# A change to a kernel

A Trainium2 kernel in raw Bass for eight cores. Each change is traced through the code before it is run; then its result is given, and at the end why.

## The inputs

From the reference program:

~~~python
kernel_name = 'mk_seq_preln_d1_jaxref_2048_b43df5'
~~~

The reference program's inputs, by name, type and shape, before any split over the cores:

~~~text
L0_attn_x: float32 [4, 4096, 2048]
L0_attn_Wq: float32 [2048, 2048]
L0_attn_bq: float32 [2048]
L0_attn_Wk: float32 [2048, 2048]
L0_attn_bk: float32 [2048]
L0_attn_Wv: float32 [2048, 2048]
L0_attn_bv: float32 [2048]
L0_attn_Wo: float32 [2048, 2048]
L0_attn_bo: float32 [2048]
L0_ffn_w_gate: float32 [8192, 2048]
L0_ffn_w_up: float32 [8192, 2048]
L0_ffn_w_down: float32 [2048, 8192]
~~~

## The kernel

This version passes the check below. Parts that the changes do not touch are left out, as marked.

~~~python
import numpy as np
from contextlib import ExitStack
import concourse.bass as bass
import concourse.mybir as mybir
from concourse.bass_utils import run_bass_kernel_spmd
F32 = mybir.dt.float32
BF16 = mybir.dt.bfloat16
FP8 = mybir.dt.float8e4
I32 = mybir.dt.int32
AF = mybir.ActivationFunctionType
ALU = mybir.AluOpType
AX = mybir.AxisListType
D = 2048
S = 4096
NH = 16
DH = 128
DF = 8192
OWN = 2048
NIC = D // 128
NW_OWN = OWN // 512
NW_KV = S // 512
NKB = S // 128
TWO_PI = 2.0 * np.pi
CH = float(np.round(TWO_PI * 2 ** 11) * 2.0 ** -11)
CM = float(np.round((TWO_PI - CH) * 2 ** 25) * 2.0 ** -25)
CL = float(np.round((TWO_PI - CH - CM) * 2 ** 39) * 2.0 ** -39)
CR = float(np.float32(TWO_PI - CH - CM - CL))
IH = float(np.float32(1.0 / TWO_PI))
IL = float(np.float32(1.0 / TWO_PI - IH))
PH = float(np.float32(np.pi / 2))
PM2 = float(np.float32(np.pi / 2 - PH))
PL2 = float(np.float32(np.pi / 2 - PH - PM2))
PIM = float(np.nextafter(np.float32(np.pi), np.float32(0.0)))
MAGIC = float(3 * 2 ** 51)
RND = float(3 * 2 ** 22)
SCALE = float(np.float32(1.0 / np.sqrt(128.0)))
class _RInst:
    __slots__ = ("incs",)
    def __init__(self):
        self.incs = []
    def then_inc(self, sem, val=1):
        self.incs.append((sem, val))
        return self
class Rec:
    FUSE = ("tensor_tensor", "tensor_scalar", "scalar_tensor_tensor", "tensor_copy",
            "tensor_reduce", "reciprocal", "memset", "activation")
    def __init__(self, name):
        self.name = name
        self.ops = []
        self.seen = {}
    def _op(self, meth, *a, **k):
        inst = _RInst()
        self.ops.append((meth, a, k, inst))
        return inst
    def __getattr__(self, meth):
        if meth.startswith("_") or meth in ("name", "ops", "seen", "replay"):
            raise AttributeError(meth)
        return lambda *a, **k: self._op(meth, *a, **k)
# ... lines 59 to 78 left out
    def __init__(self, h, name):
        self.h = h
        self.name = name
        self.v = 0
    def inc(self, inst, n=1):
        inst.then_inc(self.h, n)
        self.v += n
        return self.v
def build_program(upto=99):
    nc = bass.Bass("TRN2", target_bir_lowering=False)
    d_xkv = nc.dram_tensor("xkv", [S, D], F32, kind="ExternalInput")
    d_WqT = nc.dram_tensor("WqT", [D, D], F32, kind="ExternalInput")
    d_WkT = nc.dram_tensor("WkT", [D, D], F32, kind="ExternalInput")
    d_WvT = nc.dram_tensor("WvT", [D, D], F32, kind="ExternalInput")
    d_WoT = nc.dram_tensor("WoT", [D, D], F32, kind="ExternalInput")
    d_bqT = nc.dram_tensor("bqT", [128, NH], F32, kind="ExternalInput")
    d_bkT = nc.dram_tensor("bkT", [128, NH], F32, kind="ExternalInput")
    d_bqS = nc.dram_tensor("bqS", [128, NH], F32, kind="ExternalInput")
    d_bkS = nc.dram_tensor("bkS", [128, NH], F32, kind="ExternalInput")
    d_bvb = nc.dram_tensor("bvb", [128, D], F32, kind="ExternalInput")
    d_bob = nc.dram_tensor("bob", [128, D], F32, kind="ExternalInput")
    d_wgT = nc.dram_tensor("wgT", [D, DF], F32, kind="ExternalInput")
    d_wuT = nc.dram_tensor("wuT", [D, DF], F32, kind="ExternalInput")
    d_wdT = nc.dram_tensor("wdT", [DF, D], F32, kind="ExternalInput")
    d_qpos = nc.dram_tensor("qpos", [1, OWN], F32, kind="ExternalInput")
    d_pos = nc.dram_tensor("pos", [1, NKB + 128], F32, kind="ExternalInput")
    d_kpos = nc.dram_tensor("kpos", [128, NKB], F32, kind="ExternalInput")
    d_jcol = nc.dram_tensor("jcol", [128, 1], F32, kind="ExternalInput")
    d_sgn = nc.dram_tensor("sgn", [128, 1], F32, kind="ExternalInput")
    d_ident = nc.dram_tensor("ident", [128, 128], F32, kind="ExternalInput")
    d_out = nc.dram_tensor("out", [OWN, D], F32, kind="ExternalOutput")
    d_xlnkv = nc.dram_tensor("xlnkv", [S, D], BF16)
    d_qT = nc.dram_tensor("qTd", [D, OWN], BF16)
    d_kT = nc.dram_tensor("kTd", [D, S], BF16)
    d_v = nc.dram_tensor("vd", [NH, 128, NKB, 128], BF16)
    d_x1 = nc.dram_tensor("x1d", [OWN, D], F32)
    d_xint = nc.dram_tensor("xintd", [OWN, D], BF16)
    d_h = nc.dram_tensor("hd", [NW_OWN, DF // 512, 128, 2048], F32)
    d_w0 = nc.dram_tensor("w0d", [16, 128, 1024], FP8)
    d_wdt = nc.dram_tensor("wdtd", [4, 8, 128, 4096], FP8)
    Y = Rec("sync")
    T = Rec("tensor")
    V = Rec("vector")
    Sc = Rec("scalar")
    G = Rec("gpsimd")
    RECS = [Y, T, V, Sc, G]
    st = ExitStack()
    sems = []
    def mksem(name):
        s = Sem(st.enter_context(nc.semaphore(name)), name)
        sems.append(s)
        return s
    sT = mksem("sT")
    sV = mksem("sV")
    sS = mksem("sS")
    sG = mksem("sG")
    dm = {n: mksem("d_" + n) for n in
          ["misc", "x0", "x1", "xt0", "xt1", "w0", "st0", "st1", "q0", "q1",
           "kv0", "kv1", "c0", "c1", "h0", "h1", "o0", "o1", "p0", "p1",
           "g0", "g1", "u0", "u1", "dd0", "dd1", "wr0", "wr1", "wr2", "tn0",
           "tn1", "wa0", "wa1", "wb0", "wb1", "gx0", "gx1", "gs0", "gs1", "gi",
           "W0", "W1", "W2", "xl0", "xl1", "xl2", "ls0", "ls1", "bv", "bv1", "bv2", "kv2", "kv3", "tw", "ts", "wg0", "wg1", "wg2", "wg3", "l0", "l1", "l2", "hs0", "hs1", "hs2", "wd0", "wd1", "wd2", "wd3",
           "xi0", "xi1", "xi2", "xi3", "ob0", "ob1", "ob2", "ob3", "vs0", "vs1", "vs2", "vs3",
           "r0", "r1", "r2"] + [f"t{w}" for w in range(8)]}
    def wait(rec, *toks):
        for sem, val in toks:
            if val > rec.seen.get(sem.name, 0):
                rec.seen[sem.name] = val
                rec.wait_ge(sem.h, val)
    def barrier_all():
        for r in RECS:
            wait(r, *[(s, s.v) for s in sems])
    sb = lambda name, shape, dt: st.enter_context(nc.sbuf_tensor(name, shape, dt))
# ... lines 152 to 163 left out
    sbA = lambda name, shape, dt: pA.enter_context(nc.sbuf_tensor(name, shape, dt))
# ... lines 165 to 170 left out
    sb01 = lambda name, shape, dt: p01.enter_context(nc.sbuf_tensor(name, shape, dt))
    g_sel = sb01("g_sel", [128, 143], BF16)
# ... lines 173 to 183 left out
    big = [st.enter_context(nc.psum_tensor(f"big{i}", [128, 1024], F32)) for i in range(2)]
    pb = [big[i // 2][:, (i % 2) * 512:(i % 2 + 1) * 512] for i in range(4)]
    pb += [st.enter_context(nc.psum_tensor(f"pb{i}", [128, 512], F32))[:] for i in (4, 5)]
    prel = [(sT, 0)] * 8
    def vop(meth, *a, **k):
        wait(V, (sV, sV.v))
        return sV.inc(getattr(V, meth)(*a, **k))
    def sop(meth, *a, **k):
        wait(Sc, (sS, sS.v))
        return sS.inc(getattr(Sc, meth)(*a, **k))
    def gop(meth, *a, **k):
        wait(G, (sG, sG.v))
        return sG.inc(getattr(G, meth)(*a, **k))
    def top(meth, *a, **k):
        return sT.inc(getattr(T, meth)(*a, **k))
    gop("memset", g_ones_row[:], 1.0)
# ... lines 200 to 217 left out
    def kv_of(n):
        if n <= LAST3:
            b = (n % 3) * 6144
            return kvR[:, b:b + 3072], kvR[:, b + 3072:b + 6144], n % 3
        b = ((n - LAST3 - 1) % 2) * 8192
        return kvR[:, b:b + 4096], kvR[:, b + 4096:b + 8192], 3 + (n - LAST3 - 1) % 2
    def load_head(n):
# ... lines 225 to 236 left out
        W = 1024 * (t + 1)
# ... lines 238 to 243 left out
    with ExitStack() as p1:
        sb1 = lambda name, shape, dt: p1.enter_context(nc.sbuf_tensor(name, shape, dt))
        banks = pb + [p1.enter_context(nc.psum_tensor(f"p1b{i}", [128, 512], F32))[:]
# ... lines 247 to 252 left out
        vo = [sb1(f"p1_vo{i}", [128, 512], BF16)[:] for i in range(2)]
# ... lines 254 to 264 left out
        NEARLY = 28
        xslot = [b % 3 if b < NEARLY else b % 2 for b in range(NKB)]
        lslot = [b % 2 if b < NEARLY else 0 for b in range(NKB)]
        def x_load(b):
            xsem[xslot[b]].inc(Sc.dma_start(xb[xslot[b]], d_xkv.ap()[b * 128:(b + 1) * 128, :]),
                               16)
        def x_load_after(b):
            later = [c for c in range(b + 1, NKB) if xslot[c] == xslot[b]]
            if later:
                x_load(later[0])
# ... lines 275 to 282 left out
        def bv_load(g, *frees):
            wait(Y, *frees)
            bvsem[g].inc(Y.dma_start(bvbuf[g], d_bvb.ap()[:, g * 512:(g + 1) * 512]), 16)
            return (bvsem[g], bvsem[g].v)
# ... lines 287 to 290 left out
        KQ = [(k, g) for k in ("k", "q") for g in range(8)]
        WV = [W0f, W1f, W2f, W1f]
        WSRC = {"v": d_WvT, "k": d_WkT, "q": d_WqT}
# ... lines 294 to 299 left out
        def W_load(u, *frees):
            wait(G, *frees)
            cw = 512 if u[0] == "v" else 256
            for part in range(4):
                src = WSRC[u[0]].ap()[part * 512:(part + 1) * 512,
                                      u[1] * cw:(u[1] + 1) * cw].rearrange(
                    "(c p) o -> p c o", p=128)
                dst = wbuf[u][:, part * 4 * cw:(part + 1) * 4 * cw].rearrange(
                    "p (c o) -> p c o", c=4)
                wsm[u].inc(G.dma_start(dst, src), 16)
            wtok[u] = (wsm[u], wsm[u].v)
# ... lines 311 to 316 left out
        wait(T, (sV, sV.v), memtok)
        top("matmul", banks[7][:, 0:1], g_ones_row[:], g_c127[:], start=True, stop=True)
        wait(T, misctok)
        top("matmul", banks[6][:, 0:128], g_ones_row[:], qposr, start=True, stop=True)
        wait(V, (sT, sT.v), misctok)
        vop("tensor_copy", g_rec127[:], banks[7][:, 0:1])
# ... lines 323 to 331 left out
        def ln_stats(b):
            sl = xslot[b]
            st3 = lnS[:, (b % 3) * 32:(b % 3 + 1) * 32]
            wait(V, (xsem[sl], xsem[sl].v))
            for i in range(4):
                sV.inc(V.bn_stats(st3[:, i * 6:(i + 1) * 6], xb[sl][:, i * 512:(i + 1) * 512]))
            vop("bn_aggr", st3[:, 24:26], st3[:, 0:24])
            vop("tensor_scalar", st3[:, 26:27], st3[:, 25:26], 1e-5, None, ALU.add)
            wait(Sc, (sV, sV.v))
            sop("activation", st3[:, 27:28], st3[:, 26:27], AF.Ln)
            sop("activation", st3[:, 28:29], st3[:, 27:28], AF.Exp, bias=0.0, scale=-0.5)
            return (sS, sS.v)
        def ln_norm(b, rtok):
            sl = xslot[b]
            so = lslot[b]
            st3 = lnS[:, (b % 3) * 32:(b % 3 + 1) * 32]
            wait(V, rtok)
            vop("scalar_tensor_tensor", st3[:, 29:30], st3[:, 24:25], -1.0, st3[:, 28:29],
                ALU.mult, ALU.mult)
# ... lines 351 to 359 left out
        def turn(b):
            so = lslot[b]
            x3 = xT[b // 4][:].rearrange("p (c t) -> p c t", c=NIC)
            toks = []
            wait(T, lntok[b], identtok)
            for half in range(2):
# ... lines 366 to 373 left out
                if half == 0:
                    wait(Sc, (sT, sT.v), *x7free[b // 4])
                    sS.inc(Sc.activation(dst, src, AF.Identity))
                    toks.append((sS, sS.v))
                else:
                    wait(V, (sT, sT.v), *x7free[b // 4])
                    sV.inc(V.tensor_copy(dst, src))
                    toks.append((sV, sV.v))
                tfree[half] = toks[-1]
            lfree[so] = (sT, sT.v)
            xttok[b] = toks
        x7free = {w: [] for w in range(NW_KV)}
        vsem = [dm["vs0"], dm["vs1"], dm["vs2"], dm["vs3"]]
        vfree = [None] * 4
        nbank = [0]
        nvo = [0]
        vlast = {}
        def v_unit(b, g):
# ... lines 392 to 395 left out
            wait(T, wtok[("v", g)], *xttok[b], bankfree[bk])
            for ic in range(NIC):
                m = T.matmul(banks[bk], xT[w][:, ic * 512 + (b % 4) * 128:
                                              ic * 512 + (b % 4 + 1) * 128],
                             wb[:, ic * 512:(ic + 1) * 512],
                             start=(ic == 0), stop=(ic == NIC - 1))
            sT.inc(m)
            vlast[g] = (sT, sT.v)
            e = nvo[0] % (4 if g < 2 else 2)
            nvo[0] += 1
            wait(V, (sT, sT.v), bvtok[g])
            if vfree[e]:
                wait(V, vfree[e])
            sV.inc(V.tensor_tensor(vo[e], banks[bk], bvbuf[g], ALU.add))
            bankfree[bk] = (sV, sV.v)
            wait(Y, (sV, sV.v))
            vsem[e].inc(Y.dma_start(
                d_v.ap()[g * 4:(g + 1) * 4, :, b, :].rearrange("h p d -> p h d"),
                vo[e].rearrange("p (h d) -> p h d", h=4)), 16)
            vfree[e] = (vsem[e], vsem[e].v)
        for b in range(NKB + 2):
            if b < NKB:
# ... lines 418 to 438 left out
        for mi, (wd, Rr, Cc) in enumerate([(d_wgT, D, DF), (d_wuT, D, DF)]):
            for ti in range(Rr // 128):
                for c in range(Cc // 1024):
                    items.append((mi, wd.ap()[ti * 128:(ti + 1) * 128, c * 1024:(c + 1) * 1024]))
        wsem = [dm["wb0"], dm["wb1"]]
        wfree = [(sV, sV.v)] * 2
        wi = [0]
        wpend = []
        def wa_load():
            k = wi[0]
            if k >= len(items):
                return
            wi[0] += 1
            sl = k % 2
            wait(Y, wfree[sl])
            wsem[sl].inc(Y.dma_start(wat[sl], items[k][1]), 16)
            wpend.append((k, (wsem[sl], wsem[sl].v)))
        def wa_reduce():
            if not wpend:
# ... lines 458 to 477 left out
        def wa_step():
            wa_reduce()
# ... lines 480 to 489 left out
        NT = NKB + 128
        def tables():
# ... lines 492 to 500 left out
            wait(T, tok, bankfree[bk], postok)
            top("matmul", banks[bk][:, 0:1], g_ones_row[:], tsm[0:1, 1:2], start=True, stop=True)
            top("matmul", banks[bk][:, 128:128 + NT], g_ones_row[:], posr, start=True,
                stop=True)
            wait(Sc, (sT, sT.v))
# ... lines 506 to 553 left out
        def table_block(b, which):
            sinP, cosP = ttab[:, NKB:NT], ttab[:, NT + NKB:2 * NT]
            tab, c0 = (Ctab, 0) if which == 0 else (Stab, 64)
            out = tab[:, b * 128:(b + 1) * 128]
            vop("tensor_scalar", out, cosP, tbase[:, c0 + b:c0 + b + 1], None, ALU.mult)
            vop("scalar_tensor_tensor", out, sinP, tbase[:, c0 + 32 + b:c0 + 33 + b], out,
                ALU.mult, ALU.add)
        bvtok[2] = bv_load(2, vfree[2], vfree[3])
        tsteps, tdone, tabq = tables(), [], list(range(NKB))
        for g in (2, 3):
# ... lines 564 to 566 left out
            for b in range(NKB):
                v_unit(b, g)
                wa_step()
                if g == 2:
                    if not tdone and next(tsteps, 1):
                        tdone.append(1)
                    for _ in range(2 if tdone else 0):
                        if tabq:
                            table_block(tabq.pop(0), 0)
                else:
                    table_block(b, 1)
            while g == 2 and tabq:
                table_block(tabq.pop(0), 0)
        vend = (sV, sV.v)
        qs = [W1f[:, i * 512:(i + 1) * 512] for i in range(2)]
        t1 = [W1f[:, 1024 + i * 512:1536 + i * 512] for i in range(2)]
        t2 = W1f[:, 2048:2560]
        ro = [W1f[:, 2560 + i * 256:2816 + i * 256].bitcast(BF16) for i in range(3)]
        sq = [W1f[:, 3328 + i * 256:3584 + i * 256].bitcast(BF16) for i in range(3)]
        ones128 = bvt[:, 256:384]
        nmk, nmq = bvt[:, 0:128], bvt[:, 128:256]
        vop("memset", bvt[:, 0:256], 0.0)
        vop("memset", ones128, 1.0)
        identf = bvt[:, 384:512]
        wait(V, identtok)
        vop("tensor_copy", identf, g_ident[:])
        nmtok = (sV, sV.v)
        pN = banks[7]
        pNfree = [(sV, sV.v)]
        qsfree = [(sV, sV.v)] * 2
        rofree = [[(sV, sV.v)]] * 3
        sqfree = [(sV, sV.v)] * 3
        rsem = [dm["r0"], dm["r1"], dm["r2"]]
        ropeq = []
        sqq = []
        normq = []
        wait(Sc, vend)
        def rope_tail():
            i, kind, h, w, nw, qtok, bk = ropeq.pop(0)
            e, e3 = i % 2, i % 3
            bT, bs = (g_bkT, g_bkS) if kind == "k" else (g_bqT, g_bqS)
            c0 = w * 512 if kind == "k" else w * 1024
            wait(V, qtok)
            sV.inc(V.scalar_tensor_tensor(t1[e], banks[bk], bT[:, h:h + 1],
                                          Ctab[:, c0:c0 + 512], ALU.add, ALU.mult))
            bankfree[bk] = (sV, sV.v)
            vop("scalar_tensor_tensor", t2, qs[e], bs[:, h:h + 1], Stab[:, c0:c0 + 512],
                ALU.add, ALU.mult)
            qsfree[e] = (sV, sV.v)
            wait(V, *rofree[e3])
            vop("tensor_tensor", ro[e3], t1[e], t2, ALU.add)
            rtok = (sV, sV.v)
            wait(Y, rtok)
            dst = d_kT if kind == "k" else d_qT
            rsem[e3].inc(Y.dma_start(
                dst.ap()[h * 128:(h + 1) * 128, w * 512:(w + 1) * 512], ro[e3]), 16)
            sqq.append((i, kind, h, w, nw, rtok, (rsem[e3], rsem[e3].v)))
        def square():
            i, kind, h, w, nw, rtok, dtok = sqq.pop(0)
            e3 = i % 3
            wait(Sc, rtok, sqfree[e3])
            sS.inc(Sc.activation(sq[e3], ro[e3], AF.Square))
            rofree[e3] = [dtok, (sS, sS.v)]
            normq.append((i, kind, h, w, nw, (sS, sS.v)))
        def norm():
            i, kind, h, w, nw, stok = normq.pop(0)
            e3 = i % 3
            wait(T, stok)
            if w == 0:
                wait(T, pNfree[0])
            top("matmul", pN, g_sel[:, 15 - w:143 - w], sq[e3],
                start=(w == 0), stop=(w == nw - 1))
            sqfree[e3] = (sT, sT.v)
            if w == nw - 1:
                wait(V, (sT, sT.v))
                nm = nmk if kind == "k" else nmq
                vop("tensor_reduce", nm[0:16, h:h + 1], pN[0:16, :], AX.X, ALU.max)
                pNfree[0] = (sV, sV.v)
        i = 0
        wlast = {}
        wait(V, vlast[3])
        wait(Sc, vlast[3])
        for gi, u in enumerate(KQ):
            kind, g = u
            wb = wbuf[u]
            nw = NW_KV if kind == "k" else NW_OWN
            if gi + 1 < len(KQ):
                W_load(KQ[gi + 1], vend if gi == 0 else wlast[gi - 1])
            if gi == 10:
                stored = [(s, s.v) for s in rsem + vsem]
            if gi == 12:
                wait(Y, wlast[7], *stored)
                for n in range(3):
                    load_head(n)
            for hh in range(2):
                h = g * 2 + hh
                for w in range(nw):
                    xw = w if kind == "k" else 2 * w
                    bk = nbank[0] % 7
                    nbank[0] += 1
                    wait(T, wtok[u], bankfree[bk])
                    for ic in range(NIC):
                        m = T.matmul(banks[bk], wb[:, ic * 256 + hh * 128:
                                                   ic * 256 + (hh + 1) * 128],
                                     xT[xw][:, ic * 512:(ic + 1) * 512],
                                     start=(ic == 0), stop=(ic == NIC - 1))
                    sT.inc(m)
                    mtok = (sT, sT.v)
                    e = i % 2
                    wait(Sc, mtok, qsfree[e])
                    sS.inc(Sc.activation(qs[e][0:64, :], banks[bk][64:128, :], AF.Identity))
                    sS.inc(Sc.activation(qs[e][64:128, :], banks[bk][0:64, :], AF.Identity))
                    qtok = (sS, sS.v)
                    ropeq.append((i, kind, h, w, nw, qtok, bk))
                    if len(ropeq) > 1:
                        rope_tail()
                    if len(sqq) > 1:
                        square()
                    if len(normq) > 1:
                        norm()
                    wa_step()
                    i += 1
            wlast[gi] = (sT, sT.v)
        while ropeq:
            rope_tail()
        while sqq:
            square()
        while normq:
            norm()
        while wpend:
            wa_reduce()
        wait(T, (sV, sV.v), *[bankfree[b] for b in (3, 4)])
        for j, nm in enumerate((nmk, nmq)):
            sT.inc(T.transpose(banks[3 + j][:, 0:128], nm, identf))
            wait(V, (sT, sT.v))
            vop("tensor_reduce", g_nB[0:16, j:j + 1], banks[3 + j][0:16, 0:16], AX.X, ALU.max)
        wait(Sc, (sV, sV.v))
        sop("activation", g_nB[0:16, 0:2], g_nB[0:16, 0:2], AF.Ln)
        wait(V, (sS, sS.v))
        vop("tensor_tensor", g_nB[0:16, 2:3], g_nB[0:16, 0:1], g_nB[0:16, 1:2], ALU.add)
        wait(Sc, (sV, sV.v))
        sop("activation", g_nB[0:16, 3:4], g_nB[0:16, 2:3], AF.Exp, bias=0.0, scale=0.5)
        wait(V, (sS, sS.v))
        vop("tensor_scalar", g_Bd[0:16, :], g_ident[0:16, 0:16], g_nB[0:16, 3:4], -SCALE,
            ALU.mult, ALU.mult)
        wait(T, (sV, sV.v), bankfree[5])
        top("matmul", banks[5][:, 0:NH], ones128, g_Bd[:], start=True, stop=True)
        wait(V, (sT, sT.v))
        vop("tensor_copy", g_negB[:], banks[5][:, 0:NH])
# ... lines 716 to 719 left out
    NTB = OWN // 128
    with ExitStack() as p2:
        p2l = ExitStack()
        p2r = ExitStack()
        sb2 = lambda name, shape, dt: p2l.enter_context(nc.sbuf_tensor(name, shape, dt))
        sb3 = lambda name, shape, dt: p2r.enter_context(
            nc.sbuf_tensor(name, shape, dt, side="right"))
        sbk = lambda name, shape, dt: p2.enter_context(
            nc.sbuf_tensor(name, shape, dt, side="right"))
        pb67 = [st.enter_context(nc.psum_tensor(f"p2b{i}", [128, 512], F32)) for i in (6, 7)]
# ... lines 730 to 738 left out
        xres = [sb3(f"p2_xr{i}", [128, D], F32) for i in range(2)]
        Wosb = sb3("p2_Wo", [128, NIC * D], BF16)
        ctxT1 = sb3("p2_ctxT1", [128, NH * 512], BF16)
        ctxT = [ctxT0, ctxT1]
        NEB = 4
        LAG = 3
# ... lines 745 to 750 left out
        def wo_load(parts):
            for _ in range(parts):
                if wopart[0] < 16:
                    part = wopart[0]
                    wopart[0] += 1
                    wsem.inc(G.dma_start(Wosb[:, part * D:(part + 1) * D],
                                         d_WoT.ap()[part * 128:(part + 1) * 128, :]), 16)
        dm["misc"].inc(Y.dma_start(g_bob[:], d_bob.ap()), 16)
        bobtok = (dm["misc"], dm["misc"].v)
        def pairs_of(t):
            diag = [(8 * t + j, 8 * t + 4 + j, j * 128) for j in range(4)]
            full = [(2 * i, 2 * i + 1, None) for i in range(4 * t)]
            return [p for i in range(4) for p in (diag[i:i + 1] + full[i:i + 1])] + full[4:]
# ... lines 764 to 775 left out
        xifree = []
        xistored = {}
        lndone = []
        xrtok = {}
# ... lines 780 to 788 left out
            def add_bo():
                if tb not in xrtok:
                    wait(G, tok, bobtok)
                    xrtok[tb] = (sG, gop("tensor_tensor", xres[sl][:], xres[sl][:], g_bob[:],
                                         ALU.add))
            return add_bo
        def ln2(tb):
# ... lines 796 to 800 left out
            def store_x1():
                wait(G, (sV, sV.v))
                x1sem[sl].inc(G.dma_start(d_x1.ap()[tb * 128:(tb + 1) * 128, :], x1[:]), 16)
            def stats(i):
                def f():
                    if i == 0:
                        store_x1()
                    vop("bn_stats", bst[:, i * 6:(i + 1) * 6], x1[:, i * 512:(i + 1) * 512])
                return f
            def aggr():
                vop("bn_aggr", bag[sl][:], bst[:])
                vop("tensor_scalar", rs[sl][:], var, 1e-5, None, ALU.add)
                wait(Sc, (sV, sV.v))
                sop("activation", rs[sl][:], rs[sl][:], AF.Ln)
                sop("activation", rs[sl][:], rs[sl][:], AF.Exp, bias=0.0, scale=-0.5)
            def fmax():
                vop("tensor_reduce", mx, x1[:], AX.X, ALU.max)
            def fmin():
                vop("tensor_reduce", mn, x1[:], AX.X, ALU.min)
            def cols():
                vop("tensor_tensor", a, mx, mean, ALU.subtract)
                vop("tensor_tensor", b, mean, mn, ALU.subtract)
                vop("tensor_tensor", a, a, b, ALU.max)
                wait(V, (sS, sS.v))
                vop("tensor_tensor", a, a, rs[sl][:], ALU.mult)
                vop("tensor_scalar", a, a, 1e-5, None, ALU.max)
                vop("tensor_scalar", g_sxinv[:, tb:tb + 1], a, g_rec127[:], None, ALU.mult)
                vop("reciprocal", b, g_sxinv[:, tb:tb + 1])
                vop("tensor_tensor", s6, rs[sl][:], b, ALU.mult)
                vop("tensor_tensor", s7, mean, s6, ALU.mult)
                vop("tensor_scalar", s7, s7, -1.0, None, ALU.mult)
            def scale():
                if tb < 12:
                    wait(V, (x1sem[sl], x1sem[sl].v))
                    vop("tensor_scalar", x1[:], x1[:], s6, s7, ALU.mult, ALU.add)
                else:
                    wait(Sc, (x1sem[sl], x1sem[sl].v), (sV, sV.v))
                    sop("activation", x1[:], x1[:], AF.Identity, bias=s7, scale=s6)
            def rnd():
                wait(V, *xifree, *([(sS, sS.v)] if tb >= 12 else []))
                vop("tensor_scalar", xib[:], x1[:], RND, -RND, ALU.add, ALU.add)
                x1free[sl] = [(sV, sV.v)]
                wait(G, (sV, sV.v))
                xisem.inc(G.dma_start(d_xint.ap()[tb * 128:(tb + 1) * 128, :], xib[:]), 16)
                xifree[:] = [(xisem, xisem.v)]
                xistored[tb] = (xisem, xisem.v)
            return [stats(0), stats(1), stats(2), stats(3), aggr, fmax, fmin, cols, scale, rnd,
                    lambda: lndone.append(tb)]
        def wo_group(w, g, bank):
            tbl, dmc = g // 4, g % 4
            tb = w * 4 + tbl
            def mm(c):
                def f():
                    if c == NH - 1:
                        wait(T, ctxdone[(w, NH - 1)])
                    if c == 0:
                        wait(T, (wsem, wsem.v), ctxdone[(w, NH - 2)])
                        if bank in wofree:
                            wait(T, wofree[bank])
                    m = T.matmul(WOB[bank],
                                 ctxT[w % 2][:, c * 512 + tbl * 128:c * 512 + (tbl + 1) * 128],
                                 Wosb[:, c * D + dmc * 512:c * D + (dmc + 1) * 512],
                                 start=(c == 0), stop=(c == NH - 1))
                    if c == NH - 1:
                        sT.inc(m)
                        if g == 15:
                            ctxTfree[w % 2] = (sT, sT.v)
                        evac()
                return f
            def evac():
                while dmc == 0 and tb >= 2 and tb - 2 not in lndone:
                    vq.pop(0)()
                if tb not in xrtok:
                    pend.pop(tb)()
                wait(V, (sT, sT.v), xrtok[tb], *(x1free[tb % 2] if dmc == 0 else []))
                vop("tensor_tensor", x1b[tb % 2][:, dmc * 512:(dmc + 1) * 512], WOB[bank],
                    xres[tb % 2][:, dmc * 512:(dmc + 1) * 512], ALU.add)
                wofree[bank] = (sV, sV.v)
                if dmc == 3:
                    xrfree[tb % 2] = (sV, sV.v)
                    vq.extend(ln2(tb))
                    nxt = xr_load(tb + 2)
                    if nxt:
                        pend[tb + 2] = nxt
                        vq.append(nxt)
            return [mm(c) for c in range(NH)]
        WOB = {0: psum_o[:], 1: pb[0], 2: pb[1], 3: pb[2], 4: pb[3]}
# ... lines 888 to 891 left out
        def groups_at(t, h):
            if t == 1:
                return 0 if h < 4 else 1 + (h % 3 == 0)
            return 0 if h == 0 else 1 + (h == NH - 1)
        steps = []
        for n, (t, h) in enumerate(heads):
            pl = pairs_of(t)
            for i, pr in enumerate(pl):
                steps.append((n, t, h, i, len(pl), pr))
        done = []
        epi = []
        def consume(g):
# ... lines 904 to 924 left out
            if i == np_ - 1:
                hdone[n] = (sT, sT.v)
                epi.append((n, t, h, (sT, sT.v)))
        def epilogue():
            n, t, h, tok = epi.pop(0)
# ... lines 930 to 950 left out
        def tern0(j, step):
# ... lines 952 to 963 left out
            else:
# ... lines 965 to 969 left out
                wait(G, (sV, sV.v))
                dm["ts"].inc(G.dma_start(d_w0.ap()[j], two[:]), 16)
                tstok[0] = (dm["ts"], dm["ts"].v)
        for g in range(len(steps) + LAG):
            if g < len(steps):
                n, t, h, i, np_, (ka, kb, c0) = steps[g]
                if t == NW_OWN - 1 and 1 <= h <= 8 and i % 8 in (0, 4, 6):
# ... lines 977 to 982 left out
                if i == 0:
                    fillrate = -(-4 * len(fillq) // (3 * np_))
                bank = big[g % 2]
                wait(T, scfree[g % 2])
# ... lines 987 to 1003 left out
                if c0 is not None:
# ... lines 1005 to 1008 left out
                    etok = (sV, sV.v)
                done.append(etok)
                for _ in range(fillrate):
                    if fillq:
# ... lines 1013 to 1020 left out
            if MEAN0 <= g < MEAN0 + 16:
# ... lines 1022 to 1027 left out
                elif hop == 3:
                    wait(T, mtok)
                    top("matmul", psum_o[0:1, 0:1], col, g_ones_col[:], start=True, stop=True)
                    wait(V, (sT, sT.v))
                    vop("tensor_scalar", tot, psum_o[0:1, 0:1], 1.0 / (D * DF), 1e-5, ALU.mult,
                        ALU.max)
                    mtok = (sV, sV.v)
                elif hop == 6:
                    wait(T, mtok)
                    top("matmul", psum_o[:, 0:1], g_ones_row[:], tot, start=True, stop=True)
                    wait(V, (sT, sT.v))
                    for t_s, f in zip(wstats[mi], (-1.0, 0.5, -0.5)):
                        vop("tensor_scalar", t_s[:], psum_o[:, 0:1], f, None, ALU.mult)
                    wofree[0] = (sV, sV.v)
            if vq and (g >= len(steps) or steps[g][5][2] is None):
                vq.pop(0)()
        wofree.update({b: scfree[0] for b in (1, 2)})
        wofree.update({b: scfree[1] for b in (3, 4)})
        attn = [(s, s.v) for s in (sT, sS, sV)] + [tstok[0]]
        p2l.close()
        pA.close()
        NFW = DF // 512
        NTOK = OWN // 128
        pbx = pb + [p[:] for p in pb67]
        p4 = st.enter_context(ExitStack())
        sb4 = lambda name, shape, dt: p4.enter_context(nc.sbuf_tensor(name, shape, dt))
        ones128 = sb4("p4_ones", [128, 128], F32)
        identf = sb4("p4_identf", [128, 128], F32)
        diag = [sb4(f"p4_diag{i}", [128, 128], F32) for i in range(4)]
        hacc = sb4("p4_hacc", [128, OWN], F32)
        colg = sb4("p4_colg", [128, NTOK], F32)
        colu = sb4("p4_colu", [128, NTOK], F32)
        p4f = ExitStack()
        sbf = lambda name, shape, dt: p4f.enter_context(nc.sbuf_tensor(name, shape, dt))
        wg0 = sbf("p4_wg0", [128, 2 * NIC * 512], FP8)
        wgt, wut = [wg0[:, 0:8192]], [wg0[:, 8192:16384]]
        xiT = [sbf(f"p4_xiT{w}", [128, NIC * 512], BF16) for w in range(2)]
        Cg = sbf("p4_Cg", [128, OWN], F32)
        for e in (Y, G, V, Sc):
            wait(e, *attn)
        for j in range(16):
            ob = (wgt, wut)[j % 2][0]
            dm["dd1"].inc(Y.dma_start(ob[:, (j // 2) * 1024:(j // 2 + 1) * 1024], d_w0.ap()[j]),
                          16)
        w0tok = (dm["dd1"], dm["dd1"].v)
        gop("memset", ones128[:], 1.0)
        gop("memset", hacc[:], 0.0)
        hacctok = (sG, sG.v)
        vop("tensor_copy", identf[:], g_ident[:])
        xts = [dm["xt1"], dm["h0"], dm["x0"], dm["x1"]]
        xtok = {}
        def xi_load(w):
            wait(Y, xistored[4 * w + 3])
            for ic in range(NIC):
                xts[w].inc(Y.dma_start(
                    xiT[w][:, ic * 512:(ic + 1) * 512],
                    d_xint.ap()[w * 512:(w + 1) * 512, ic * 128:(ic + 1) * 128],
                    transpose=True), 16)
            xtok[w] = (xts[w], xts[w].v)
        def row_prep(col):
            for b in range(4):
                vop("tensor_scalar", diag[b][:], identf[:], col[:, b:b + 1], None, ALU.mult)
            return (sV, sV.v)
        def row_mm(bank, *free):
            wait(T, hacctok, *free)
            for b in range(4):
                m = T.matmul(pbx[bank][:, b * 128:(b + 1) * 128], ones128[:], diag[b][:],
                             start=True, stop=True)
            sT.inc(m)
        def gate_row(w, bank):
            wait(V, (sT, sT.v))
            vop("tensor_copy", Cg[:, w * 512:(w + 1) * 512], pbx[bank][:])
        def gate_cols(w):
            c = slice(w * 4, w * 4 + 4)
            vop("tensor_scalar", colg[:, c], g_sxinv[:, c], swn_g[:], None, ALU.mult)
            vop("tensor_scalar", colu[:, c], g_sxinv[:, c], swn_u[:], None, ALU.mult)
            return row_prep(colg[:, c])
        rowfree = [ctxfree[0], ctxfree[1]]
        xi_load(0)
        xi_load(1)
        for g in range(16):
            if g % 4 == 0 and g < 12:
                dtok = gate_cols(g // 4)
            for f in wo_group(3, g, g % 5):
                f()
            if g % 4 == 2 and g < 12:
                row_mm(4 + (g // 4) % 2, dtok, rowfree[(g // 4) % 2])
            if g % 4 == 3 and g < 12:
                gate_row(g // 4, 4 + (g // 4) % 2)
                rowfree[(g // 4) % 2] = (sV, sV.v)
            for _ in range(3):
                if vq:
                    vq.pop(0)()
        wodone = [(sT, sT.v), (sV, sV.v), (sS, sS.v)] + [(xs, xs.v) for xs in xsem]
        p2r.close()
        sbr = lambda name, shape, dt: p2r.enter_context(
            nc.sbuf_tensor(name, shape, dt, side="right"))
        if True:
            xiT += [sbr(f"p4_xiT{w}", [128, NIC * 512], BF16) for w in (2, 3)]
            wfb = [sbr(f"p4_wf{i}", [128, 2048], F32) for i in range(3)]
            wpb = sbr("p4_wp", [128, 2048], BF16)
            wg1 = sbr("p4_wg1", [128, 2 * NIC * 512], FP8)
            wgt.append(wg1[:, 0:8192])
            wut.append(wg1[:, 8192:16384])
            wdb = [sbr(f"p4_wdb{i}", [128, 2048], FP8) for i in range(2)]
            hb = [sbr(f"p4_hb{i}", [128, 512], F32) for i in range(3)]
            tgb = [sbr(f"p4_tg{i}", [128, 512], F32) for i in range(2)]
            abb = [sbr(f"p4_ab{i}", [128, 512], F32) for i in range(2)]
            for e in (Y, G, V, Sc):
                wait(e, *wodone)
            xi_load(2)
            sgb = [sbr(f"p4_sg{i}", [128, 512], F32) for i in range(2)]
            wlsem = [dm["tn0"], dm["tn1"], dm["wr0"]]
# ... lines 1141 to 1144 left out
            def w_load(src, k):
                sl = k % 3
                if wlfree[sl]:
                    wait(Y, wlfree[sl])
                wlsem[sl].inc(Y.dma_start(wfb[sl][:].rearrange("p (c o) -> p c o", c=src.shape[1])
                                          if len(src.shape) == 3 else wfb[sl][:], src), 16)
                return (wlsem[sl], wlsem[sl].v)
            def tern_a(k, ltok, tau):
                wait(V, ltok, (sV, sV.v))
                vop("tensor_scalar", wpb[:], wfb[k % 3][:], tau[:], None, ALU.is_gt)
            def tern_b(k, out, ntau, free):
                if free:
                    wait(V, free)
                vop("scalar_tensor_tensor", out, wfb[k % 3][:], ntau[:], wpb[:],
                    ALU.is_lt, ALU.subtract, saturate=False)
                wlfree[k % 3] = (sV, sV.v)
            def stripe_jobs(fw):
                slf = fw % 2
                jobs = []
                for grp in range(4):
                    for wT, ob, tau, ntau in [(d_wgT, wgt[slf], tau_g, ntau_g),
                                              (d_wuT, wut[slf], tau_u, ntau_u)]:
                        src = wT.ap()[grp * 512:(grp + 1) * 512,
                                      fw * 512:(fw + 1) * 512].rearrange(
                            "(c p) o -> p c o", p=128)
                        jobs.append((src, ob[:, grp * 2048:(grp + 1) * 2048], tau, ntau,
                                     None))
                return jobs
            def down_jobs(fw):
                jobs = []
                for ti in range((fw - 7) * 8, (fw - 6) * 8) if 7 <= fw < 15 else ():
                    jobs.append((d_wdT.ap()[ti * 128:(ti + 1) * 128, :], wdb[ti % 2][:],
                                 tau_d, ntau_d, ti))
                return jobs
# ... lines 1179 to 1187 left out
            def mean_load():
                k = wmn[0]
                if k < DF // 128:
                    wmn[0] += 1
                    if wmfree[k % 2]:
                        wait(G, wmfree[k % 2])
                    wmsem[k % 2].inc(G.dma_start(wmb[k % 2][:],
                                                 d_wdT.ap()[k * 128:(k + 1) * 128, :]), 16)
                    wmq.append((k, (wmsem[k % 2], wmsem[k % 2].v)))
            def mean_sum():
                if wmq:
                    k, tok = wmq.pop(0)
                    wait(Sc, tok)
                    sS.inc(Sc.activation(wmb[k % 2][:], wmb[k % 2][:], AF.Abs,
                                         accum_out=wmcol[:, k:k + 1]))
                    wmfree[k % 2] = (sS, sS.v)
                    mean_load()
            def mean_down(bank, free):
                wait(V, wmfree[0], wmfree[1])
                vop("tensor_reduce", wmean[:, 0:1], wmcol[:], AX.X, ALU.add)
                wait(T, (sV, sV.v), free)
                top("matmul", pbx[bank][:, 0:1], ones128[:], wmean[:, 0:1], start=True,
                    stop=True)
                wait(V, (sT, sT.v))
                vop("tensor_scalar", wmean[:, 1:2], pbx[bank][:, 0:1], 1.0 / (D * DF), 1e-5,
                    ALU.mult, ALU.max)
                vop("tensor_scalar", swn_d[:], wmean[:, 1:2], -1.0, None, ALU.mult)
                vop("tensor_scalar", tau_d[:], wmean[:, 1:2], 0.5, None, ALU.mult)
                vop("tensor_scalar", ntau_d[:], wmean[:, 1:2], -0.5, None, ALU.mult)
            queue = []
            loaded = []
            def feed_load():
                if queue:
                    k = job[0]
                    job[0] += 1
                    j = queue.pop(0)
                    loaded.append((k, j, w_load(j[0], k)))
            stripefree = [None, None]
            def tern_first():
                k, (src, out, tau, ntau, ti), ltok = loaded[0]
                tern_a(k, ltok, tau)
# ... lines 1229 to 1244 left out
            sttok = {}
            sttok[0] = w0tok
            last15 = []
            w3 = 0
# ... lines 1249 to 1257 left out
            def row_max():
                e, w, tok = late.pop(0)
                ha = hacc[:, w * 512:(w + 1) * 512]
                wait(V, tok, accfree[w])
                sV.inc(V.tensor_tensor(ha, ha, abb[e][:], ALU.max))
                abfree[e] = accfree[w] = (sV, sV.v)
# ... lines 1264 to 1270 left out
            QG = [(w, g) for w in range(NW_OWN) for g in range(16)]
            ql = []
            nq = [0]
            def hq_of(w, g):
                return hqt[(w * 4 + g // 4) % 6][:, (g % 4) * 2048:(g % 4 + 1) * 2048]
            def q_load():
                k = len(ql)
                if k < len(QG):
                    sl = k % 3
                    if lfree[sl]:
                        wait(G, lfree[sl])
                    wait(G, *htoks[QG[k]])
                    lsem[sl].inc(G.dma_start(wfb[sl][:], d_h.ap()[QG[k][0], QG[k][1]]), 16)
                    ql.append((lsem[sl], lsem[sl].v))
            def q_do(*frees):
                k = nq[0]
                nq[0] += 1
                w, g = QG[k]
                sl = k % 3
                wait(V, ql[k])
                hv = wfb[sl][:].rearrange("p (a t) -> p a t", a=4)
                fb = Fb[:, w * 512:(w + 1) * 512].unsqueeze(1).broadcast_to([128, 4, 512])
                vop("tensor_tensor", hv, hv, fb, ALU.mult)
                wait(V, *frees)
                vop("tensor_scalar", hq_of(w, g), wfb[sl][:], RND, -RND, ALU.add, ALU.add)
                lfree[sl] = qtok[(w, g)] = (sV, sV.v)
# ... lines 1297 to 1316 left out
            def h_row(w, bank, dtok, free):
                row_mm(bank, dtok, free)
                wait(V, (sT, sT.v))
                vop("tensor_copy", Fb[:, w * 512:(w + 1) * 512], pbx[bank][:])
                return (sV, sV.v)
# ... lines 1322 to 1326 left out
            def wd_load():
                k = len(wl)
                if k < len(wq):
                    w, dmc, c = wq[k]
                    sl = k % 4
                    if wdfree2[sl]:
                        wait(Y, wdfree2[sl])
                    wdsem[sl].inc(Y.dma_start(wds[sl], d_wdt.ap()[dmc, c]), 16)
                    wl.append((wdsem[sl], wdsem[sl].v))
            for fw in range(NFW):
                slf = fw % 2
                if fw + 1 < NFW:
                    queue += stripe_jobs(fw + 1)
                queue += down_jobs(fw)
                while queue and len(loaded) < 3:
                    feed_load()
                units = [(fs, w) for fs in range(4) for w in range(NW_OWN)]
                if fw in (0, NFW - 1):
                    units.sort(key=lambda u: u[1])
                if True:
                    for u, (fs, w) in enumerate(units):
# ... lines 1348 to 1363 left out
                        while vq and i < 12:
                            vq.pop(0)()
                            if len(vq) % 3 == 0:
                                break
                        if fw == 0 and w3 is not None and not vq:
                            if w3 == 0:
                                xi_load(3)
                                dtok = gate_cols(3)
                            elif w3 == 3:
# ... lines 1373 to 1380 left out
                        wait(T, xtok[w], sttok[fw], bankfree[bg])
                        for ic in range(NIC):
                            mm = T.matmul(pbx[bg][:],
                                          wgt[slf][:, ic * 512 + fs * 128:
                                                   ic * 512 + (fs + 1) * 128],
                                          xiT[w][:, ic * 512:(ic + 1) * 512],
                                          start=(ic == 0), stop=(ic == NIC - 1))
                        gtok = (sT, sT.inc(mm))
                        wait(T, bankfree[bu])
                        for ic in range(NIC):
                            mm = T.matmul(pbx[bu][:],
                                          wut[slf][:, ic * 512 + fs * 128:
                                                   ic * 512 + (fs + 1) * 128],
                                          xiT[w][:, ic * 512:(ic + 1) * 512],
                                          start=(ic == 0), stop=(ic == NIC - 1))
                        utok = (sT, sT.inc(mm))
                        e = i % 2
# ... lines 1398 to 1515 left out
def _finalize(nc, st, RECS):
    with nc.Block() as block:
        block.sync(lambda e: RECS[0].replay(e))
        block.tensor(lambda e: RECS[1].replay(e))
        block.vector(lambda e: RECS[2].replay(e))
        block.scalar(lambda e: RECS[3].replay(e))
        block.gpsimd(lambda e: RECS[4].replay(e))
    st.close()
    return nc
def build(upto=99):
    nc, st, RECS = build_program(upto)
    return _finalize(nc, st, RECS)
def own_index(par):
    return np.concatenate([np.arange(128 * g, 128 * (g + 1)) for g in range(par, NKB, 2)])
def kv_index(par):
    blocks = []
    for t in range(NW_OWN):
        for q in (par, 1 - par):
            blocks += [8 * t + 2 * j + q for j in range(4)]
    return np.concatenate([np.arange(128 * g, 128 * (g + 1)) for g in blocks])
def host_inputs(inputs):
# ... lines 1537 to 1564 left out
    jcol = np.tile(np.arange(64, dtype=np.float32), 2).reshape(128, 1)
# ... lines 1566 to 1582 left out
def kernel(**inputs):
    in_maps = host_inputs(inputs)
    nc = build()
    res = run_bass_kernel_spmd(nc, in_maps, core_ids=list(range(8)))
    out = np.empty((4, S, D), np.float32)
    for c in range(8):
        b, par = c // 2, c % 2
        out[b, own_index(par)] = np.asarray(res.results[c]["out"])
    return out
~~~

## The check

Each version is built for the chip and then run in the instruction-level simulator with its race detector on. The run must end, and the outputs must be finite and agree with the reference within bounds. A version can fail by a data race, a semaphore race, a deadlock, NaN or inf, wrong values, a read of memory that it has not written, or a refusal by the build. The simulator fills memory that was never written with NaN and refuses most reads of bytes that still belong to an earlier tile.

## Change 1, to the kernel above

~~~diff
--- before.py
+++ after.py
@@ -682,7 +682,7 @@
                         rope_tail()
                     if len(sqq) > 1:
                         square()
-                    if len(normq) > 1:
+                    if len(normq) > 2:
                         norm()
                     wa_step()
                     i += 1
@@ -1076,10 +1076,10 @@
         vop("tensor_copy", identf[:], g_ident[:])
         xts = [dm["xt1"], dm["h0"], dm["x0"], dm["x1"]]
         xtok = {}
-        def xi_load(w):
-            wait(Y, xistored[4 * w + 3])
-            for ic in range(NIC):
-                xts[w].inc(Y.dma_start(
+        def xi_load(w, q=Y, part=range(NIC)):
+            wait(q, xistored[4 * w + 3])
+            for ic in part:
+                xts[w].inc(q.dma_start(
                     xiT[w][:, ic * 512:(ic + 1) * 512],
                     d_xint.ap()[w * 512:(w + 1) * 512, ic * 128:(ic + 1) * 128],
                     transpose=True), 16)
@@ -1104,12 +1104,12 @@
             return row_prep(colg[:, c])
         rowfree = [ctxfree[0], ctxfree[1]]
         xi_load(0)
-        xi_load(1)
         for g in range(16):
             if g % 4 == 0 and g < 12:
                 dtok = gate_cols(g // 4)
             for f in wo_group(3, g, g % 5):
                 f()
+            xi_load(1, Sc, [g])
             if g % 4 == 2 and g < 12:
                 row_mm(4 + (g // 4) % 2, dtok, rowfree[(g // 4) % 2])
             if g % 4 == 3 and g < 12:
~~~

### Trace

1. The hunks.
- Hunk 1: `norm()` now runs when `len(normq) > 2`. It touches `sq` (3 slots), `pN` = `banks[7]`, `sqfree`, `pNfree` and `nmk`/`nmq`.
- Hunk 2: `xi_load` gains a queue `q` and a list `part`. It touches `xiT[w]`, `d_xint` and `xts[w]`.
- Hunk 3: `xi_load(1)` leaves Y. In its place `xi_load(1, Sc, [g])` follows each `wo_group(3, g, g % 5)`, for g = 0..15. It touches `xiT[1]`, `dm["h0"]` and the scalar queue.

2. Is a `sq` slot overwritten before its late norm has read it? First trips:
- i=1 runs rope_tail 0, and i=2 runs rope_tail 1 and square 0.
- i=3 runs square 1, and i=4 runs square 2, so `normq` holds 0,1,2 and norm 0 runs.
- i=5 runs square 3 on slot 0, whose `sqfree[0]` was set by norm 0 at i=4.
- In general square(i-2) needs norm(i-5), which is recorded at trip i-1.

`wait(Sc, rtok, sqfree[e3])` therefore carries the right token. Three slots suffice with nothing to spare.

3. Can that tighter ring lock up? At trip i, Sc waits for norm(i-5). T reaches it after the projection of trip i-1, and it needs `stok` from square(i-5), recorded at trip i-3. The projection at i-1 needs `bankfree` for a bank 7 units older, set by a rope_tail long recorded. Each wait points to something recorded earlier, so no cycle forms.

4. Does the accumulation in `pN` stay whole across heads? The queue is FIFO, so w=0..7 (k) or 0..3 (q) still arrive in order. `if w == 0: wait(T, pNfree[0])` follows the reduce recorded inside the previous head's last norm. Projections use `nbank[0] % 7`, banks 0..6, so bank 7 is not shared with them. At the end, two entries remain after the last trip. `while sqq` squares the rest: with 2 pending plus 2 more squares, are slots missing? Let N be the last index. After trip N, `ropeq` holds N, `sqq` holds N-1, and `normq` holds N-3, N-2. Squares N-1 and N need norms N-4 and N-3. Norm N-4 ran at trip N, but norm N-3 has not been recorded when square N is built.

5. So what does `sqfree[N%3]` hold then? It still holds the token of norm N-6, because norm N-3 is recorded only in the following `while normq`. Square N writes `sq[N % 3]`, which is the slot of N-3, with a stale wait. N counts 16·8 + 16·4 = 192 trips, so N = 191. Before the tail, `while ropeq: rope_tail()` leaves `sqq` = [190, 191] and `normq` = [188, 189]. `while sqq` runs square 190 on slot 1 (norm 187, recorded at trip 191, so covered) and square 191 on slot 2. Slot 2's unread owner is 188 (188 % 3 = 2), whose norm is recorded later.

6. Does another wait order norm 188 before square 191? `wait(Sc, rtok, sqfree[2])` has `rtok` from V's rope add of 191, and V there depends on `qtok` and `rofree`, neither on norm 188. On T, norm 188 comes after the projection of trip 191 and after norm 187. Square 191 needs projection 191 through V, and square 190 needs norm 187; neither includes norm 188. Norm 188's matmul reads `sq[2]`, and Sc writes it with no ordering.

7. With the old limit of 1, `normq` held only N-2 = 189 after trip 191. Norm 188 had been recorded, so square 191 waited for it. The fault is new. If the overwrite wins, window 0 of the last q head's four windows (188 = 184+4, w=0) is summed from window 3's squares. The result feeds only a maximum for the bound, so values might hardly move, but the access pair is unordered.

8. The transposes. Sc waited on `attn` before the loop, and `xi_load` adds `xistored[7]`, so `xiT[1]` and its source are ready. `part` covers ic 0..15, `xtok[1]` ends at the full count, and T reads after it. The Trainium skill states that DMA transposes issued from SP and from ACT, in flight together, can silently corrupt both destinations. `xi_load(0)` on Y is not awaited by Sc, so this is a chip hazard; whether the simulator shows it is not visible here.

9. Left out are `replay`, `wa_reduce` and parts of `tables`; nothing printed there orders square 191 after norm 188.

10. Ranking: the drain reuses `sq[2]` with the token of norm 185 while norm 188 is unread. It comes first in program order and exists on every schedule as an unordered pair. The two transpose streams come later. The forecast is a data race on `sq[2]`.

Verdict before the run: it fails with a data race (chance of passing: 6 in 100).

### Result

The version failed with a data race.

~~~text
RaceCondition: Single-core race (core 0)
WRITE(p1_W1) without proper synchronization with prior op READ(p1_W1) which is PE instruction #5825, but this WRITE is only synchronized with PE instructions through #5824.
Prior Instruction I-8736 :  PE Matmult out=[dt.float32@p1b7_set:[[512, 128], [1, 512]]] in=[dt.bfloat16@p1_W1_set+7680:[[8192, 128], [1, 512]], dt.bfloat16@g_sel_set+15:[[143, 128], [1, 128]]] start_tensor_calc=True stop_tensor_calc=False tile_size=(128, 128) tile_position=(0, 0)  update:S[sT]++1
Current Instruction I-34548 : ACT Activation wait:S[sV]>=1293 out=[dt.bfloat16@p1_W1_set+7680:[[8192, 128], [1, 512]]] in=[dt.bfloat16@p1_W1_set+6144:[[8192, 128], [1, 512]], 0, 1, 0] func=ActivationFunctionType.Square  update:S[sS]++1
~~~

## Trying a fix

Step 5 found it: `p1_W1_set+7680` is `sq[2]`, PE #5825 (`g_sel_set+15`, start True) is norm 188, and the ACT Square is 191. Interleaving `norm()` in the drain records norm 188 first. Step 8's two transpose streams also need completion waits.

~~~diff
--- before.py
+++ after.py
@@ -692,4 +692,5 @@
         while sqq:
             square()
+            norm()
         while normq:
             norm()
@@ -1105,4 +1106,5 @@
         rowfree = [ctxfree[0], ctxfree[1]]
         xi_load(0)
+        wait(Sc, xtok[0])
         for g in range(16):
             if g % 4 == 0 and g < 12:
@@ -1136,4 +1138,5 @@
             for e in (Y, G, V, Sc):
                 wait(e, *wodone)
+            wait(Y, xtok[1])
             xi_load(2)
             sgb = [sbr(f"p4_sg{i}", [128, 512], F32) for i in range(2)]
~~~

The drain becomes square 190, norm 188, square 191, norm 189, then norms 190 and 191. Square 191 now takes norm 188's token, and `normq` is never empty at a call. The two transpose waits name DMAs recorded earlier, so no cycle is seen. What remains is a second fault behind the first, such as `dm["h0"]` or `xiT[1]` used from the scalar queue, whose earlier uses are partly left out. Chance of passing: 85 in 100.

The patched version passed the check.

The run confirms that the reported pair on `sq[2]` is gone and that no second fault shows in the check; the patched version was not run on a chip. `norm()` in the drain cures the fault with no order beyond what the slot needs. The two transpose waits, which no run tested alone, give up the overlap of `xiT[1]` with `xiT[0]` and of `xiT[2]` with `xiT[1]`, and `Sc` activations queue behind the first wait.

## Why change 1 failed

The deciding rule comes from the code: a wait takes the token stored when it is recorded, so square 191, recorded before norm 188, took the token of norm 185. With the old limit, norm 188 was recorded in trip 191, so square 191 waited for it.

No semaphore orders the pair on a chip either. The window is narrow there, because V does the rope of 191 after the reduce that norm 188 awaits. Damage is possible, but no run on a chip shows it.

The trace in hindsight. The forecast was right. Steps 4 to 6 decided it. Step 2's "Three slots suffice" holds only for the trips of the loop; steps 4 and 5 correct it for the drain.

The result settles the drain pair. It does not settle step 8, the transposes issued from SP and from ACT, which by the Trainium skill can silently corrupt both destinations when in flight together. The printed code of the failing version orders neither stream after the other, and the run stopped before showing anything there. The patched version keeps the `Sc` calls and orders the streams by `wait(Sc, xtok[0])` and `wait(Y, xtok[1])`; its pass does not show whether the check would have reported them without those waits.

Step 9 relied on left-out lines of `replay` and `wa_reduce` adding no order; the message bears this out for this pair.

To carry over. When a consumer over a ring of slots is made to lag one trip further, run the drain loops by hand too: the steady trips may just fit while the drain records the producer before the consumer's token exists.
